# A change to a kernel

A Trainium2 kernel in raw Bass. Each change is traced through the code before it is run; then its result is given, and at the end why.

## The inputs

From the reference program:

~~~python
kernel_name = 'mk_macaron_d1_jaxref_r4_24a286'
~~~

The reference program's inputs, by name, type and shape:

~~~text
L0_attn_x: float32 [2, 2048, 256]
L0_attn_Wq: float32 [256, 256]
L0_attn_bq: float32 [256]
L0_attn_Wk: float32 [256, 256]
L0_attn_bk: float32 [256]
L0_attn_Wv: float32 [256, 256]
L0_attn_bv: float32 [256]
L0_attn_Wo: float32 [256, 256]
L0_attn_bo: float32 [256]
L0_ffn_gate_w: float32 [16, 256]
L0_ffn_Wg: float32 [16, 512, 256]
L0_ffn_Wu: float32 [16, 512, 256]
L0_ffn_Wd: float32 [16, 256, 512]
L0_ffn_Ws_g: float32 [512, 256]
L0_ffn_Ws_u: float32 [512, 256]
L0_ffn_Ws_d: float32 [256, 512]
~~~

## The kernel

This version passes the check below. Parts that the changes do not touch are left out, as marked.

~~~python
from contextlib import ExitStack
import numpy as np
B, S, D = 2, 2048, 256
N = B * S
P = 128
NT = N // P
TPB = S // P
NQ = NT // 4
E, F = 16, 512
CAP = S * 2 // E
H, HD = 16, 16
VW = HD + 1
DC = D // P
FC = F // P
ROW = D + E
WQ = 16
EPS = 1e-5
# ... lines 18 to 24 stand in the diff
BIASED = 62
TURNED = 16
NBITS = 30
# ... lines 28 to 32 left out
class Signal:
    def __init__(self, sem, by):
        self.sem, self.by, self.base, self.total = sem, by, 0, 0
    def part(self, ins, amount):
        ins.then_inc(self.sem, amount)
        self.total += amount
    def done(self, ins):
        self.part(ins, self.by)
    def bump(self, eng):
# ... lines 42 to 48 stand in the diff
class Steps:
    def __init__(self, sem, names):
        self.sem, self.names, self.K = sem, names, len(names)
        self.at = {n: k for k, n in enumerate(names)}
# ... lines 53 to 57 left out
    def wait(self, eng, name, i, d=0):
        v = self.value(name, i, d)
        if isinstance(v, int) and v <= 0:
            return
        eng.wait_ge(self.sem, v)
    def done(self, ins, name):
        assert self.names[self.next] == name, (self.names[self.next], name)
        self.next = (self.next + 1) % self.K
        ins.then_inc(self.sem, 1)
    def skip(self, eng, i, names):
        first = self.at[names[0]]
        v = i * self.K + first
        if v > 0:
            eng.wait_ge(self.sem, v)
# ... lines 72 to 74 left out
        eng.sem_inc(self.sem, len(names))
# ... lines 76 to 82 left out
class Program:
    def __init__(self, nc, ins, out):
        import concourse.bass as bass
        from concourse import mybir
        self.nc, self.bass, self.ins, self.out = nc, bass, ins, out
# ... lines 88 to 90 left out
        def dram(name, shape):
            return nc.dram_tensor(name, shape, self.f32, kind="Internal").ap()
        self.x1 = dram("x_after_ffn1", [N, D])
# ... lines 94 to 96 left out
        self.shift = dram("shift", [B * H, 2, S])
    def counter(self, name, by=1):
        if name not in self.signals:
            self.signals[name] = Signal(self.own.sem(name), by)
        return self.signals[name]
    def region(self, st, name, size):
        at = self.nc.sbuf_base + -self.nc.sbuf_base % 32
        st.sb(name, [P, size // 4])
        assert self.nc.sbuf_base == at + size
        return lambda n_, shape, dt, off=0: self.nc.alloc_sbuf_tensor_at(
            f"{name}_{n_}_{self.nc.next_id()}", shape, dt, offset=at + off)
    def settle(self, eng):
        eng.sem_inc(self.settled, 1)
    def scope(self):
        st = ExitStack()
        nc = self.nc
        tag = f"{nc.next_id()}_"
        st.sb = lambda name, shape, dt=self.f32: st.enter_context(nc.sbuf_tensor(tag + name, shape, dt))
        st.ps = lambda name, shape, dt=self.f32: st.enter_context(nc.psum_tensor(tag + name, shape, dt))
        st.sem = lambda name: st.enter_context(nc.semaphore(tag + name))
        st.steps = lambda name, names: Steps(st.sem(name), names)
# ... lines 118 to 120 left out
    def load_stack(self, eng, dst, a, b, head, sem):
        tab, ds = self.head_rows(a, b), self.bass.ds
        for lo, n in ((0, 2 * HD), (2 * HD, HD)) if a == 0 else ((0, HD), (HD, 2 * HD)):
            eng.dma_start(dst[lo:lo + n, :].bitcast(self.f32), tab[0:n, ds(head - b * H, 1), :]).then_inc(sem, 16)
# ... lines 125 to 128 left out
    def load_constants(self, st):
        nc, ALU = self.nc, self.ALU
        self.ident = st.sb("ident", [P, P])
        self.tri = st.sb("tri", [P, P], self.bf16)
        self.ones = st.sb("ones", [P, P], self.bf16)
        self.ones32 = st.sb("ones32", [P, P])
        G = P // WQ
        route = st.sb("route", [P, P + G + 8 + 1 + B * E + P])
# ... lines 137 to 141 left out
        self.same_expert = route[:, P + G + 9 + B * E:]
        self.bits = st.sb("bits", [P, NBITS], self.i32)
        self.powers = st.sb("powers", [P, NBITS])
# ... lines 145 to 154 stand in the diff
            s_in, s_id, s_gate, s_cast = self.own.sem("in"), self.own.sem("ident_in"), self.own.sem("gate_in"), self.own.sem("cast")
            @blk.sync
            def _(sp):
                def load_x(q):
                    self.counter(f"x{q}", 16).done(sp.dma_start(self.first_x[:, q, :, :], self.ins["x"].rearrange("(q t p) d -> q p t d", t=4, p=P)[q]))
                load_x(0)
                sp.dma_start(self.ident[:, :], self.ins["c_ident"]).then_inc(s_id, 16)
                sp.dma_start(raw[:, :], self.ins["c_masks"]).then_inc(s_in, 16)
                sp.dma_start(self.bits[:, :], self.ins["c_bits"]).then_inc(s_in, 16)
                sp.dma_start(gate[:, :, :], self.ins["gate_wT"].rearrange("(c p) e -> p c e", p=P)).then_inc(s_gate, 16)
                sp.dma_start(route[:, :], self.ins["c_route"]).then_inc(s_id, 16)
                for q in range(1, EARLY):
# ... lines 167 to 169 left out
            def _(g):
                for tt in range(TPB):
                    g.memset(self.tile_of[:, tt, :], float(tt))
            @blk.vector
            def _(dve):
                dve.memset(self.ones32[:, :], 1.0)
                dve.memset(self.eps[:, :], EPS)
                dve.memset(self.gate[:, :, :].bitcast(self.f32), 0.0).then_inc(s_cast, 1)
                dve.wait_ge(s_in, 32)
                for k, m in enumerate((self.tri, self.ones)):
                    dve.tensor_copy(m[:, :], raw[:, k * P:(k + 1) * P])
# ... lines 181 to 183 left out
                at = 3 * 2 * E
                dve.tensor_copy(self.gate[:, :, at:at + E], gate[:, :, :]).then_inc(s_cast, 1)
                dve.wait_ge(s_cast, 2)
# ... lines 187 to 193 stand in the diff
        KN = 6
        with self.scope() as t, nc.Block() as blk:
            KB = 1024
            region = lambda name, size: self.region(t, name, size)
            base = nc.sbuf_base + -nc.sbuf_base % 32
            assert base == self.stage_at
            weights_at = [region("weights0", 24 * KB)]
            raw = [t.sb("raw_g", [P, DC, F]), t.sb("raw_u", [P, DC, F])]
            columns_at = [region(f"columns{h}", 32 * KB) for h in range(2)]
            raw.append(t.sb("raw_d", [P, FC, D]))
            assert nc.sbuf_base == base + XQ_AT
            hidden_at = region("hidden", 32 * KB)
            weights_at.append(region("weights1", 24 * KB))
            XT = [columns_at[h]("XT", [P, J, DC, W], f32r) for h in range(2)]
            wts = [weights_at[k]("wts", [P, 6, DC * F], f32r) for k in range(2)]
            xn_all = weights_at[0]("xn", [P, KN, 4, D], f32)
            hT = [hidden_at(f"hT{h}", [P, 2, FC, W], f32r, 16 * KB * h) for h in range(2)]
            xq_all = hidden_at("xq", [P, J, 4, D], f32)
            gl, hf = t.sb("gl", [P, 2, W]), t.sb("hf", [P, 2, W])
            eo = t.sb("eo", [P, 2, 4, D])
# ... lines 214 to 218 left out
            st6, mv = t.sb("st6", [P, 2, 4, 6]), t.sb("mv", [P, 2, 4, 2])
            std, rstd, shift = (t.sb(n_, [P, 2, 4]) for n_ in ("std", "rstd", "shift"))
# ... lines 221 to 233 left out
            pG, pU = (lambda b: pGU[:, b, :]), (lambda b: pGU[:, 2 + b, :])
# ... lines 235 to 238 left out
            def xq(q):
                return held(q) if ready else (self.first_x if q < first else xq_all)[:, q, :, :]
            def xn(q):
# ... lines 242 to 249 left out
            s_x = [sig(f"x{q}", 16) for q in range(J)]
# ... lines 251 to 254 left out
            s_so = [sig(f"shared_out{k}", 16) for k in range(2)]
            s_rows = [sig(f"gathered{k}", 64) for k in range(2)]
            s_sc = [sig(f"scattered{k}", 64) for k in range(2)]
            s_lg, s_lgT = sig("pe_lg"), sig("act_lgT")
            s_LT, s_L, s_turned, s_T, s_G, s_U, s_D, s_tot, s_rpe = (sig("pe_" + n_) for n_ in
                ("LT", "L", "rows", "T", "G", "U", "D", "tot", "route"))
            s_std, s_xn, s_xh, s_ex, s_gelu, s_hh, s_wh = (sig("act_" + n_) for n_ in
                ("std", "xn", "xh", "ex", "gelu", "hh", "wh"))
            s_st6, s_mv, s_rstd, s_shift, s_xl, s_soft, s_rowed, s_mul, s_hl, s_ev, s_wl, s_wt, s_dif, s_cnt, s_v, s_go, s_hot, s_idx = (
# ... lines 264 to 270 left out
            TE = TPB * E
# ... lines 272 to 277 left out
            hi, lo = t.sb("hi", [P, B * TE], bf16), t.sb("lo", [P, B * TE], bf16)
# ... lines 279 to 405 left out
            tv, xv, ov = quads(self.table[:, 0:D]), quads(x), quads(out)
# ... lines 407 to 413 left out
            def _(sp):
                def load_x(q):
                    s_x[q].done(sp.dma_start(xq(q), xv[q]))
                def load_weight(e, w):
                    s_wl.wait(sp, 3 * (e - 1) + w + 1)
                    s_raw[w].done(sp.dma_start(raw[w][:, :, :], expert_src[w][e]))
                def load_residual(d):
                    s_so[d % 2].wait(sp, d // 2)
# ... lines 422 to 433 left out
                for w in range(3):
                    s_wls.wait(sp, w + 1)
                    s_raw[w].done(sp.dma_start(raw[w][:, :, :], expert_src[w][0]))
                with nc.allow_non_contiguous_dma(reason="64-byte rows"):
                    for b in range(B):
                        for j in range(4):
                            s_scores.part(sp.dma_start(self.table[:, D:ROW].rearrange("(b j t p) e -> b j p t e", b=B, t=4, p=P)[b][j],
# ... lines 441 to 444 left out
                    load_weight(1, w)
                for d in range(4, J):
                    load_residual(d)
# ... lines 448 to 457 stand in the diff
                    if q >= ready:
                        t_.wait_ge(*s_xn.at(q - ready + 1))
# ... lines 460 to 465 left out
                    for j in range(4):
                        for c in range(DC):
                            m = t_.transpose(pT(q, c)[:, j * P:(j + 1) * P], xn(q)[:, j, c * P:(c + 1) * P], self.ident[:, :])
                    s_LT.done(m)
                def logits(q):
                    t_.wait_ge(*s_xl.at(2 * (q + 1)))
                    b, r = q // 4, q % 4
                    for c in range(DC):
# ... lines 474 to 490 left out
                def gu(s, f, hook={}):
                    i = s - 1
                    n, k, col = 4 * i + f, slot(i), column(i)
                    if f == 0:
# ... lines 495 to 497 left out
                        else:
                            s_wl.wait(t_, 3 * (i - J) + 2)
# ... lines 500 to 509 left out
                def rows_down(d, q, c, to):
                    k = slot(d)
                    rows_ = slice(q * P, (q + 1) * P)
                    return self.product3(t_, to, hT[0][:, d % 2, c, rows_], hT[1][:, d % 2, c, rows_],
                                         weight(k, 2, 0)[:, c, :], weight(k, 2, 1)[:, c, :], c == 0, c == FC - 1)
                def down(s, h, hook={}):
                    d = s - 2
                    if h == 0:
# ... lines 518 to 520 left out
                        else:
                            s_wl.wait(t_, 3 * (d - J) + 3)
# ... lines 523 to 532 left out
                def last_down(d):
                    t_.wait_ge(*s_hl.at(4 * d + FC - 1))
                    s_wl.wait(t_, 3 * (d - J) + 3)
# ... lines 536 to 544 left out
                def turn(item, c):
                    if c == 0:
                        s_rows[item % 2].wait(t_, (item - J) // 2 + 1)
                    if item > J:
                        s_xl.wait(t_, 2 * (item - 1) + c + 1)
# ... lines 550 to 579 left out
                for s in range(J + 1, NI + 2):
                    if s <= NI:
                        gu(s, 0)
                        gu(s, 1)
                    if s < NI:
                        turn(s, 0)
                        turn(s, 1)
                    if s > NI:
                        last_down(NI - 1)
                    elif s > J + 1:
                        down(s, 0)
                        down(s, 1)
# ... lines 592 to 597 stand in the diff
                    n = q - ready
                    a.wait_ge(*s_mv.at(n + 1))
                    s_rstd.wait(a, n - 1)
                    s_std.done(a.activation(std[:, n % 2, :], mv[:, n % 2, :, 1], ACT.Sqrt, bias=self.eps[:, :]))
                def normalize(q):
                    n = q - ready
                    a.wait_ge(*s_shift.at(n + 1))
                    if ready:
# ... lines 606 to 609 left out
                    for j in range(4):
                        m = a.activation(xn(q)[:, j, :], xq(q)[:, j, :], ACT.Identity, bias=shift[:, n % 2, j:j + 1],
                                         scale=rstd[:, n % 2, j:j + 1])
                    s_xn.done(m)
                def columns(q):
                    a.wait_ge(*s_LT.at(q + 1))
                    for c in range(DC):
                        s_xh.done(a.activation(XT[0][:, q, c, :], pT(q, c), ACT.Copy))
                def gathered(item):
                    s_U.wait(a, 4 * (item - 1))
                    for c in range(DC):
                        s_T.wait(a, 2 * (item - J) + c + 1)
# ... lines 622 to 630 left out
                def hidden(s, f):
# ... lines 632 to 637 left out
                    if f == 0:
                        s_D.wait(a, 2 * (i - 1))
                    s_hh.done(a.activation(hT[0][:, i % 2, f, :], hf[:, f % 2, :], ACT.Copy))
                def split(item, w):
                    s_raw[w].wait(a, item - J + 2)
# ... lines 643 to 646 left out
                    elif w < 2:
                        s_U.wait(a, 4 * (item - 1))
                    else:
                        s_D.wait(a, 2 * (item - 1))
# ... lines 651 to 682 left out
                a.wait_ge(*s_xn.at(J - ready))
                for s in range(1, NI + 1):
                    if s == J + 1:
                        gathered(J)
                    if J < s < NI:
# ... lines 688 to 692 left out
                        split(J, s - 1)
                    if J < s < NI:
                        gathered(s)
# ... lines 696 to 701 stand in the diff
                    n = q - ready
                    if not ready:
                        v.wait_ge(*s_x[q].at(1))
                    s_mv.wait(v, n - 1)
                    for j in range(4):
                        m = v.bn_stats(st6[:, n % 2, j, :], xq(q)[:, j, :])
                    s_st6.done(m)
                    v.wait_ge(*s_st6.at(n + 1))
                    s_std.wait(v, n - 1)
                    s_shift.wait(v, n - 1)
                    self.settle(v)
                    for j in range(4):
                        m = v.bn_aggr(mv[:, n % 2, j, :], st6[:, n % 2, j, :])
                    s_mv.done(m)
                def scale(q):
                    n = q - ready
                    v.wait_ge(*s_std.at(n + 1))
                    s_xn.wait(v, n - 1)
                    s_rstd.done(v.reciprocal(rstd[:, n % 2, :], std[:, n % 2, :]))
                    v.wait_ge(*s_rstd.at(n + 1))
                    s_shift.done(v.scalar_tensor_tensor(shift[:, n % 2, :], mv[:, n % 2, :, 0], -1.0, rstd[:, n % 2, :],
                                                        ALU.mult, ALU.mult))
                def low_columns(q):
                    for c in range(DC):
                        v.wait_ge(*s_xh.at(2 * q + c + 1))
                        s_xl.done(v.tensor_tensor(XT[1][:, q, c, :], pT(q, c), XT[0][:, q, c, :].bitcast(f32), ALU.subtract))
# ... lines 728 to 775 left out
                def gathered(item):
                    for c in range(DC):
                        v.wait_ge(*s_xh.at(2 * item + c + 1))
                        s_xl.done(v.tensor_tensor(XT[1][:, column(item), c, :], turned(c),
                                                  XT[0][:, column(item), c, :].bitcast(f32), ALU.subtract))
                def evacuate(s, h):
                    d = s - 2
                    k = d % 2
                    if h == 0:
                        if d < J:
                            v.wait_ge(*s_res[k].at(d // 2 + 1))
                        else:
                            s_so[k].wait(v, J // 2)
                            s_sc[k].wait(v, (d - J) // 2)
                            s_wt.wait(v, d - J + 1)
                    v.wait_ge(*s_D.at(2 * d + h + 1))
# ... lines 792 to 798 left out
                def evacuate_last(d):
                    k = d % 2
                    s_sc[k].wait(v, (d - J) // 2)
# ... lines 802 to 806 left out
                def gate_weights(item):
                    s_ev.wait(v, 2 * (item - 1))
                    col = xr[:, item % 2, :, :].rearrange("p q w -> p w q")[:, D + item - J:D + item - J + 1, :]
                    s_wt.done(v.tensor_copy(wt[:, item % 2, :].unsqueeze(1), col))
                def split(item, w):
                    s_wh.wait(v, 3 * (item - J + 1) + w + 1)
# ... lines 813 to 881 left out
                for s in range(J + 1, NI + 2):
# ... lines 883 to 889 left out
                    if s < NI:
                        gathered(s)
                        split(s, 1)
                    if s > NI:
                        evacuate_last(NI - 1)
# ... lines 895 to 897 left out
                    if s < NI:
                        gate_weights(s)
                        split(s, 2)
                    if s <= NI:
                        mul(s, 2)
# ... lines 903 to 908 stand in the diff
                    k, e = item % 2, item - J
                    if e >= 2:
                        s_T.wait(g, 2 * (e - 1))
                        s_wt.wait(g, e - 1)
                    self.settle(g)
                    rows_ = idx[:, e, :, :].rearrange("p b h -> p (b h)")
                    for q in range(4):
                        s_rows[k].part(g.indirect_dma_start(xr[:, k, q, :], None, self.table[:, :],
                                                            bass.IndirectOffsetOnAxis(rows_[:, q:q + 1], 0)), 16)
                def scatter(item):
                    k, e = item % 2, item - J
                    if e == 0:
                        for n_ in range(2):
                            s_so[n_].wait(g, J // 2)
                    else:
                        s_sc[1 - k].wait(g, (e - 1) // 2 + 1)
                    rows_ = idx[:, e, :, :].rearrange("p b h -> p (b h)")
                    for q in range(4):
                        if item == NI - 1:
                            g.wait_ge(*s_evq.at(q + 1))
                            self.settle(g)
# ... lines 930 to 937 stand in the diff
                        s_wh.done(g.tensor_copy(weight(1, w, 0), raw[w][:, :, :]))
                    s_wh.wait(g, w + 1)
                    n = weight(1, w, 0).shape[1] // 2
                    for half in range(2):
                        part = slice(half * n, (half + 1) * n)
                        m = g.tensor_tensor(weight(1, w, 1)[:, part, :], raw[w][:, part, :], weight(1, w, 0)[:, part, :].bitcast(f32),
                                            ALU.subtract)
                    s_wls.done(m)
                for q in range(ready, J):
                    if ready:
                        split_shared(q - ready)
                    g.wait_ge(*s_xn.at(q - ready + 1))
                    if not ready and q >= KN:
                        s_stored[q % KN].wait(g, 1)
                    s_stored[ring(q)].done(g.dma_start(tv[q], xn(q)))
                    if not ready and 3 <= q <= 5:
# ... lines 954 to 966 left out
                for s in range(J + 1, NI + 2):
                    if J + 1 < s + 1 < NI and s > J:
# ... lines 969 to 971 left out
        for made in self.signals.values():
            made.base = made.total
    def projections(self, st, x):
        nc, ALU, ACT, bass, AX = self.nc, self.ALU, self.ACT, self.bass, self.AX
# ... lines 976 to 992 stand in the diff
            half = [both[:, :, h, :, :] for h in range(2)]
            squares = t.sb("squares", [P, 6, W], bf16)
            norm, top = t.sb("norm", [P, J // 2]), t.sb("top", [P, 1])
            best, prod = t.sb("best", [1, 2]), t.sb("prod", [1, 1])
            zero, warm = self.sq_at("zero", [B * H, 512], f32), t.sb("warm", [1, 1])
            pX = t.ps("pX", [P, DC, W])
            pQ = t.ps("pQ", [P, 3, W])
# ... lines 1000 to 1014 stand in the diff
            s_clear = self.s_clear
            xv = x.rearrange("(q t p) d -> q p t d", t=4, p=P)
            @blk.sync
# ... lines 1018 to 1024 stand in the diff
                        sp.wait_ge(*s_lo.at(n + 1))
                    else:
                        sp.wait_ge(*s_last.at(n - POOL_LOW + 1))
                    bb, cc = q // (J // B), q % (J // B)
# ... lines 1029 to 1036 stand in the diff
                        load(k + 1)
                    part = slice(k * W, (k + 1) * W)
                    s_trig[min(k, 1)].done(sp.dma_start(trig[:, :, part], self.ins["c_rope"][:, :, part]))
                sp.wait_ge(*s_clear.at(1))
                s_zero.done(sp.dma_start(self.shift.rearrange("h c (k s) -> h (c k) s", s=512),
                                         zero[:, :].unsqueeze(1).to_broadcast([B * H, 2 * S // 512, 512])))
                load(3)
                for q in range(J):
                    if q + 4 < J:
                        load(q + 4)
                    for half_ in range(2):
                        store(2 * q + half_)
                        if (q, half_) in HEAD_AFTER:
                            hh = HEAD_AFTER.index((q, half_))
                            sp.wait_ge(*s_clear.at(3))
                            sp.wait_ge(*s_zero.at(1))
# ... lines 1053 to 1055 left out
            def _(t_):
                def turn(q):
                    t_.wait_ge(*s_xn.at(q + 1))
                    for c in range(DC):
                        s_xl.wait(t_, 2 * (q - 1) + c + 1)
                        for j in range(4):
                            m = t_.transpose(pX[:, c, j * P:(j + 1) * P], xn[:, q % 2, j, c * P:(c + 1) * P], self.ident[:, :])
                        s_T.done(m)
# ... lines 1064 to 1070 stand in the diff
                        m = self.product3(t_, pQ[:, n % 3, :], w[0][:, c, cols], w[1][:, c, cols],
                                          xT[0][:, q % 2, c, :], xT[1][:, q % 2, c, :], c == 0, c == DC - 1)
# ... lines 1073 to 1079 stand in the diff
                            t_.matmul(pQ[:, 0, :], w[h][:, c, cols], xT[0][:, 0, c, :], start=(c, h) == (0, 0), stop=False)
                    for c in range(DC):
                        t_.wait_ge(*s_xl.at(c + 1))
                        m = t_.matmul(pQ[:, 0, :], w[0][:, c, cols], xT[1][:, 0, c, :], start=False, stop=c == DC - 1)
                    s_Q.done(m)
                def values(q):
                    for r in range(2):
                        s_ve.wait(t_, 2 * (q - 1) + r + 1)
                        for j in range(2):
                            tok = slice((2 * r + j) * P, (2 * r + j + 1) * P)
                            for c in range(DC):
                                m = self.product3(t_, pV[:, r, j, :], xT[0][:, q % 2, c, tok], xT[1][:, q % 2, c, tok],
                                                  w[0][:, c, 2 * D:], w[1][:, c, 2 * D:], c == 0, c == DC - 1)
                        s_V.done(m)
                def norms(q):
                    t_.wait_ge(*s_sq.at(4 * (q + 1)))
                    s_norm.wait(t_, q // 2)
                    for a_ in range(2):
                        at = 64 * a_ + 32 * (q % 2)
# ... lines 1099 to 1106 stand in the diff
                        m = t_.transpose(pX[:, c, j * P:(j + 1) * P], xn[:, 0, j, c * P:(c + 1) * P], self.ident[:, :])
                        if j == 3:
                            s_T.done(m)
# ... lines 1110 to 1123 left out
                norms(J - 1)
                t_.wait_ge(*s_top.at(1))
                s_tt.done(t_.transpose(pN[0:1, 0:P], top[:, :], self.ident[:, :]))
# ... lines 1127 to 1141 stand in the diff
                def columns(q):
                    s_V.wait(a, 2 * (q - 1))
                    for c in range(DC):
                        a.wait_ge(*s_T.at(2 * q + c + 1))
                        s_xh.done(a.activation(xT[0][:, q % 2, c, :], pX[:, c, :], ACT.Copy))
                def square(n):
                    a.wait_ge(*s_turn.at(n + 1))
                    s_N.wait(a, (n - 6) // 4 + 1)
                    a.wait_ge(*s_c.at(1))
                    s_sq.done(a.activation(squares[:, n % 6, :], pQ[:, n % 3, :], ACT.Square, bias=bias[:, n % 4:n % 4 + 1]))
                def high(n):
                    a.wait_ge(*(s_y.at(n + 1) if n < 2 * J - 1 else s_last_y.at(1)))
                    self.s_rows[n % KS].wait(a, n // KS)
                    s_hi.done(a.activation(half[0][:, n % KS, :, :], turns[n % 3][:, 0:2, :], ACT.Copy))
                def value(q):
                    for r in range(2):
                        a.wait_ge(*s_V.at(2 * q + r + 1))
                        dst = self.vres[:, 4 * q + 2 * r:4 * q + 2 * r + 2, 0:H * VW].rearrange("p t (h w) -> p t h w", w=VW)
                        a.wait_ge(*s_clear.at(2))
# ... lines 1161 to 1170 stand in the diff
                    square(4 * q + 1)
                    if q >= 1:
                        high(2 * q - 1)
                    if q + 2 < J:
                        deviation(q + 2)
                    if q + 1 < J:
                        columns(q + 1)
# ... lines 1178 to 1182 left out
                    value(q)
                high(2 * J - 1)
                a.activation(warm[:, :], self.eps[0:1, :], ACT.Exp)
# ... lines 1186 to 1211 stand in the diff
                    for c in range(DC):
                        v.wait_ge(*s_xh.at(2 * q + c + 1))
                        s_xl.done(v.tensor_tensor(xT[1][:, q % 2, c, :], pX[:, c, :], xT[0][:, q % 2, c, :].bitcast(f32), ALU.subtract))
                def rotate(n):
                    q, u, k = n // 4, n % 2, n // 2 % 3
                    v.wait_ge(*s_Q.at(n + 1))
                    v.wait_ge(*s_c.at(1))
                    if n < 4 * (S // W):
                        v.wait_ge(*(s_trig[1].at(S // W - 1) if q else s_trig[0].at(1)))
                    s_lo.wait(v, n // 2 - 2)
                    at = (q % (J // B)) * W
                    for to, cs in ((u, 0), (3 - u, 1)):
                        m = v.scalar_tensor_tensor(turns[k][:, to, :], pQ[:, n % 3, :], bias[:, n % 4:n % 4 + 1],
                                                   trig[:, cs, at:at + W], ALU.add, ALU.mult)
                    s_turn.done(m)
                def largest(q):
                    v.wait_ge(*s_N.at(q + 1))
                    s_norm.done(v.tensor_reduce(norm[:, q // 2:q // 2 + 1], pN[:, :], AX.X, ALU.max))
                s_set.done(v.memset(head_of[:, :], 0.0))
# ... lines 1231 to 1241 stand in the diff
                    if q + 2 < J:
                        statistics(q + 2)
                        scale(q + 2)
                    if q + 1 < J:
                        low_columns(q + 1)
# ... lines 1247 to 1250 left out
                def low(n):
                    v.wait_ge(*s_hi.at(n + 1))
                    s_last.done(v.tensor_tensor(half[1][:, n % KS, :, :], turns[n % 3][:, 0:2, :],
                                                half[0][:, n % KS, :, :].bitcast(f32), ALU.subtract))
                k = (2 * J - 1) % 3
                s_turn.wait(v, 4 * J)
                v.tensor_tensor(turns[k][:, 0, :], turns[k][:, 0, :], turns[k][:, 2, :], ALU.subtract)
                s_last_y.done(v.tensor_tensor(turns[k][:, 1, :], turns[k][:, 1, :], turns[k][:, 3, :], ALU.add))
# ... lines 1259 to 1264 left out
                s_flag.done(v.tensor_reduce(best[:, :], pN[0:1, 0:P].rearrange("p (a h) -> p a h", a=2), AX.X, ALU.max))
                v.wait_ge(*s_flag.at(1))
                s_flag.done(v.tensor_tensor(prod[:, :], best[:, 0:1], best[:, 1:2], ALU.mult))
                v.wait_ge(*s_flag.at(2))
                s_flag.done(v.tensor_scalar(self.unsafe[:, :], prod[:, :], SAFE_NORMS, None, ALU.is_gt))
                low(POOL_LOW + 2)
# ... lines 1271 to 1280 stand in the diff
                s_clear.done(g.memset(heads[:, :, :, HD:HD + 1], 1.0))
                s_clear.done(g.memset(self.sk[:, 0, :, :].bitcast(f32), 1.0))
                def turned(n):
                    k = n % 3
                    g.wait_ge(*s_turn.at(2 * (n + 1)))
                    g.tensor_tensor(turns[k][:, 0, :], turns[k][:, 0, :], turns[k][:, 2, :], ALU.subtract)
                    s_y.done(g.tensor_tensor(turns[k][:, 1, :], turns[k][:, 1, :], turns[k][:, 3, :], ALU.add))
                def low(n):
                    g.wait_ge(*s_hi.at(n + 1))
                    s_lo.done(g.tensor_tensor(half[1][:, n % KS, :, :], turns[n % 3][:, 0:2, :],
                                              half[0][:, n % KS, :, :].bitcast(f32), ALU.subtract))
# ... lines 1292 to 1295 left out
    def load_projection_weights(self, sp):
        s_w = self.counter("proj_w", 16)
        s_w.done(sp.dma_start(self.qkv_raw[:, :, 0:2 * D], self.ins["WqkT"].rearrange("(c p) f -> p c f", p=P)))
        s_w.done(sp.dma_start(self.qkv_raw[:, :, 2 * D:], self.ins["WvT"].rearrange("(c p) f -> p c f", p=P)))
    def exact_shift(self):
        nc, ALU, ACT, bass, AX = self.nc, self.ALU, self.ACT, self.bass, self.AX
        KR, NEG = 3 * HD, -1e30
        OFF = S - P
        with self.scope() as t, nc.Block() as blk:
# ... lines 1305 to 1316 left out
            s_ld, s_st, s_go = self.own.sem("load"), self.own.sem("store"), self.own.sem("go")
            s_mask, s_ident, s_again = self.own.sem("mask"), self.own.sem("ident"), self.own.sem("again")
# ... lines 1319 to 1328 left out
            def _(sp):
                def run(sp):
# ... lines 1331 to 1334 left out
                    def head(b, h):
# ... lines 1336 to 1338 left out
                        dve_h.wait(sp, "lo", h)
# ... lines 1340 to 1343 left out
                    for h in range(4):
                        sp.dma_start(self.shift_rows(0, h), self.shift[h]).then_inc(s_again, 16)
# ... lines 1346 to 1348 left out
            def _(g):
# ... lines 1350 to 1356 left out
            def _(v):
# ... lines 1358 to 1381 left out
            def _(t_):
                def run(t_):
                    t_.wait_ge(s_mask, 2)
                    t_.wait_ge(s_ident, 1)
                    def head(b, h):
                        with t_.Fori(0, TPB) as q:
                            dve_t.wait(t_, "query", h * TPB + q)
# ... lines 1389 to 1394 left out
                        dve_t.wait(t_, "max", h * TPB + (TPB - 1))
# ... lines 1396 to 1398 left out
    def load_head(self, sp, g, hh, cols, loaded):
        k, pair, base = g % 2, hh // 2, 64 * (hh % 2)
# ... lines 1401 to 1411 left out
        at = 64 * (hh % 2) + 3 * HD
# ... lines 1413 to 1415 left out
    def attention(self, x, out):
        nc, ALU, ACT, bass = self.nc, self.ALU, self.ACT, self.bass
        f32, f32r, sig = self.f32, self.f32r, self.counter
# ... lines 1419 to 1424 left out
        with self.scope() as t, nc.Block() as blk:
# ... lines 1426 to 1432 left out
            st6, mv = t.sb("st6", [P, 4, 6]), t.sb("mv", [P, 4, 2])
            var, half_var, root, square, shift = (t.sb(n_, [P, 4]) for n_ in ("var", "half_var", "root", "square", "shift"))
            seed = t.sb("seed", [P, 4], self.i32)
            wo = [t.sb(f"wo{h}", [P, DC, D], f32r) for h in range(2)]
            bias, bias_v = t.sb("bias", [P, D]), t.sb("bias_v", [P, DC])
            turned_at = self.region(t, "turned", 4 * 1024)
            yT = [turned_at(f"yT{h}", [P, 512], f32r, 2048 * h) for h in range(2)]
            raw = turned_at("raw", [P, DC, D], f32)
# ... lines 1441 to 1476 left out
            first = {j: min(n for n, i_ in enumerate(items) if i_[0] == j) for j in range(len(blocks))}
# ... lines 1478 to 1544 left out
            s_w, s_b = sig("attn_w", 16), sig("attn_bias", 16)
# ... lines 1546 to 1554 left out
            s_copy, s_rs, s_y, s_yq, s_free, s_yT, s_wh, s_xb = (sig("attn_dve_" + n_) for n_ in
# ... lines 1556 to 1560 left out
            def _(sp):
# ... lines 1562 to 1604 left out
            def _(t_):
# ... lines 1606 to 1659 left out
                def project(m_, c, r):
                    t_.wait_ge(*s_wh.at(2))
                    k, n_ = split_no[m_, c], place[m_, c, r]
# ... lines 1663 to 1666 left out
                    else:
                        s_free.wait(t_, n_)
# ... lines 1669 to 1689 left out
            def _(a):
# ... lines 1691 to 1704 left out
            def _(g):
# ... lines 1706 to 1718 left out
            def _(v):
                blocks_of = lambda a_: a_.rearrange("p (k d) -> p k d", d=2 * HD)
                flat = lambda a_: a_.rearrange("p k d -> p (k d)")
                def turn(j, part=slice(0, 512)):
                    v.wait_ge(*s_O.at(final[j] + 1))
                    s_y.wait(v, j)
# ... lines 1725 to 1739 left out
                def split(m, c, part=slice(0, 512), again=0):
# ... lines 1741 to 1744 left out
                    v.wait_ge(*s_y.at(last_of(m, c) + 1 + again))
# ... lines 1746 to 1756 left out
                def add(m, c, r):
# ... lines 1758 to 1769 left out
                def statistics(m):
                    v.wait_ge(*s_free.at(place[m, 1, 1] + 1))
                    for j in range(4):
                        i = v.bn_stats(st6[:, j, :], mine_of(m)[:, j, :])
                    link(i)
                    self.settle(v)
                    for j in range(4):
                        i = v.bn_aggr(mv[:, j, :], st6[:, j, :])
                    link(i)
# ... lines 1779 to 1793 left out
                for n in range(NW):
# ... lines 1795 to 1800 left out
                    if n == 60:
                        v.wait_ge(*s_w.at(1))
                        s_wh.done(v.tensor_copy(wo[0][:, :, :], raw[:, :, :]))
                        v.wait_ge(*s_wh.at(1))
# ... lines 1805 to 1825 left out
    def attn(self, x, out):
        sig = self.counter
        with self.scope() as st:
            assert nc_at(self.nc) == self.stage_at
            self.sq_at, self.sk_at = (self.region(st, n_, 32 * 1024) for n_ in ("sq", "sk"))
            self.sq = self.sq_at("rows", [P, 2, 2, S], self.f32r)
            self.sk = self.sk_at("rows", [P, 2, 2, S], self.f32r)
            self.s_clear = sig("pool_clear")
            self.vres = st.sb("vres", [P, NT, H * VW + 16])
            self.rows_at = self.region(st, "rows", 32 * 1024)
            assert nc_at(self.nc) == self.stage_at + XQ_AT + 32 * 1024
            self.unsafe = st.sb("unsafe", [1, 1], self.i32)
# ... lines 1838 to 1840 left out
            self.projections(st, x)
            self.exact_shift()
            self.attention(x, out)
def build(nc, ins, out):
    prog = Program(nc, ins, out)
# ... lines 1846 to 1852 stand in the diff
    a = {k: np.asarray(v) for k, v in inputs.items()}
    p = np.arange(P)
    same = (p[:, None] % E == p[None, :] % E) & (p[:, None] // (P // B) == p[None, :] // (P // B))
    masks = np.concatenate([p[:, None] <= p[None, :], np.ones((P, P))], 1).astype(np.float32)
# ... lines 1857 to 1864 left out
    by_half = lambda w: w.reshape(H, 2, HF, -1).transpose(1, 2, 0, 3).reshape(D, -1)
# ... lines 1866 to 1883 left out
def kernel(**inputs):
# ... lines 1885 to 1889 left out
    ins = {n: nc.dram_tensor(n, a.shape, mybir.dt.from_np(a.dtype), kind="ExternalInput").ap()
# ... lines 1891 to 1895 left out
~~~

## The check

Each version is built for the chip and then run in the instruction-level simulator with its race detector on. The run must end, and the outputs must be finite and agree with the reference within bounds. A version can fail by a data race, a semaphore race, a deadlock, NaN or inf, wrong values, a read of memory that it has not written, or a refusal by the build. The simulator fills memory that was never written with NaN and refuses most reads of bytes that still belong to an earlier tile.

## Change 1, to the kernel above

~~~diff
--- before.py
+++ after.py
@@ -18,7 +18,8 @@
 SAFE_NORMS = 14000.0
 XQ_AT = 100 * 1024
 EARLY = 2
-WARM = 32
+WARM = 64
+LEAD_AT = 16 * 1024
 QKV_AT = 216 * 1024
 AHEAD, READY = 4, 5
 LOADS = 30
@@ -42,7 +43,7 @@
         eng.sem_inc(self.sem, self.by)
         self.total += self.by
     def at(self, n):
-        return self.sem, self.base + n * self.by
+        return self.sem, self.base + int(n * self.by)
     def wait(self, eng, n):
         if n > 0:
             eng.wait_ge(*self.at(n))
@@ -145,10 +146,14 @@
         self.gate = st.sb("gate", [P, DC, 7 * 2 * E], self.f32r)
         self.eps = st.sb("eps", [P, 1])
         self.tile_of = st.sb("tile_of", [P, TPB, E], self.bf16)
+        self.lead = st.sb("lead", [P, 2, 4])
         self.settled = st.sem("settled")
         self.stage_at = nc.sbuf_base + -nc.sbuf_base % 32
         self.first_x = nc.alloc_sbuf_tensor_at("first_x", [P, EARLY, 4, D], self.f32, offset=self.stage_at + XQ_AT)
         self.xn_ahead = nc.alloc_sbuf_tensor_at("xn_ahead", [P, AHEAD, 4, D], self.f32, offset=self.stage_at)
+        self.lead_w = [nc.alloc_sbuf_tensor_at(f"lead_w{h}", [P, DC, 3 * D], self.f32r, offset=self.stage_at + LEAD_AT + h * DC * 3 * D * 4)
+                       for h in range(2)]
+        self.lead_x = nc.alloc_sbuf_tensor_at("lead_x", [P, 4, D], self.f32, offset=self.stage_at + LEAD_AT + 2 * DC * 3 * D * 4)
         self.qkv_raw = nc.alloc_sbuf_tensor_at("qkv_raw", [P, DC, 3 * D], self.f32, offset=QKV_AT)
         with self.scope() as t, nc.Block() as blk:
             raw, gate = t.sb("raw", [P, 2 * P]), t.sb("gate_raw", [P, DC, E])
@@ -187,7 +192,7 @@
                 dve.tensor_tensor(self.gate[:, :, at + E:at + 2 * E], gate[:, :, :], self.gate[:, :, at:at + E].bitcast(self.f32),
                                   ALU.subtract).then_inc(s_cast, 1)
                 dve.wait_ge(s_cast, 3)
-    def ffn(self, x, out, first=0, ready=0, following=None):
+    def ffn(self, x, out, first=0, ready=0, lead=False):
         nc, ALU, ACT, AX, bass = self.nc, self.ALU, self.ACT, self.AX, self.bass
         f32, f32r, bf16 = self.f32, self.f32r, self.bf16
         J, NI, W = NQ, NQ + E, 4 * P
@@ -448,10 +453,15 @@
                 for e in range(2, E):
                     for w in range(3):
                         load_weight(e, w)
-                if following:
-                    following(sp)
+                if lead:
+                    self.load_projection_weights(sp)
+                    s_wl.wait(sp, 3 * E)
+                    for k in range(2):
+                        s_so[k].wait(sp, J // 2 + 1)
+                    self.counter("proj_x_first", 16).done(sp.dma_start(self.lead_x[:, :, :], ov[0]))
                 for k in range(2):
-                    s_sc[k].wait(sp, E // 2)
+                    s_sc[k].wait(sp, E // 2 - k / 2)
+                    s_so[k].wait(sp, J // 2 + 1)
             @blk.tensor
             def _(t_):
                 def turn_x(q):
@@ -592,6 +602,10 @@
                     if s <= NI:
                         gu(s, 2)
                         gu(s, 3)
+                if lead:
+                    for _ in range(WARM):
+                        t_.matmul(pG(0)[:, 0:TPB * E], self.ones[:, :], self.tile_of[:, :, :].rearrange("p t e -> p (t e)"),
+                                  start=True, stop=True)
             @blk.scalar
             def _(a):
                 def deviation(q):
@@ -696,6 +710,13 @@
                         split(s, 2)
                     hidden(s, 2)
                     hidden(s, 3)
+                if lead:
+                    s_D.wait(a, 2 * (NI - 1))
+                    s_wl.wait(a, 3 * E)
+                    self.counter("proj_w", 16).wait(a, 2)
+                    s_wh.done(a.activation(self.lead_w[0][:, :, :], self.qkv_raw[:, :, :], ACT.Copy))
+                    s_mv.wait(a, J + 1)
+                    s_std.done(a.activation(std[:, J % 2, :], mv[:, J % 2, :, 1], ACT.Sqrt, bias=self.eps[:, :]))
             @blk.vector
             def _(v):
                 def statistics(q):
@@ -903,6 +924,28 @@
                         mul(s, 3)
                         low(s, 2)
                         low(s, 3)
+                if lead:
+                    self.counter("proj_w", 16).wait(v, 2)
+                    s_wh.wait(v, 3 * E + 1)
+                    s_wl.done(v.tensor_tensor(self.lead_w[1][:, :, :], self.qkv_raw[:, :, :], self.lead_w[0][:, :, :].bitcast(f32),
+                                              ALU.subtract))
+                    self.counter("proj_x_first", 16).wait(v, 1)
+                    s_mv.wait(v, J)
+                    for j in range(4):
+                        m = v.bn_stats(st6[:, J % 2, j, :], self.lead_x[:, j, :])
+                    s_st6.done(m)
+                    s_st6.wait(v, J + 1)
+                    s_std.wait(v, J)
+                    self.settle(v)
+                    for j in range(4):
+                        m = v.bn_aggr(mv[:, J % 2, j, :], st6[:, J % 2, j, :])
+                    s_mv.done(m)
+                    s_std.wait(v, J + 1)
+                    s_rstd.done(v.reciprocal(self.lead[:, 0, :], std[:, J % 2, :]))
+                    s_rstd.wait(v, J + 1)
+                    s_shift.done(v.scalar_tensor_tensor(self.lead[:, 1, :], mv[:, J % 2, :, 0], -1.0, self.lead[:, 0, :],
+                                                        ALU.mult, ALU.mult))
+                    s_shift.wait(v, J + 1)
             @blk.gpsimd
             def _(g):
                 def gather(item):
@@ -930,8 +973,12 @@
                         elif q % 2 == 0:
                             g.wait_ge(*s_ev.at(2 * item + q // 2 + 1))
                             self.settle(g)
-                        s_sc[k].part(g.indirect_dma_start(out, bass.IndirectOffsetOnAxis(rows_[:, q:q + 1], 0), eo[:, k, q, :],
-                                                          None, compute_op=ALU.add), 16)
+                        sent = g.indirect_dma_start(out, bass.IndirectOffsetOnAxis(rows_[:, q:q + 1], 0), eo[:, k, q, :],
+                                                    None, compute_op=ALU.add)
+                        if item == NI - 1 and q < 2:
+                            s_so[q].done(sent)
+                        else:
+                            s_sc[k].part(sent, 16)
                 def split_shared(w):
                     if ready:
                         s_raw[w].wait(g, 1)
@@ -976,17 +1023,19 @@
         f32, f32r, bf16, sig = self.f32, self.f32r, self.bf16, self.counter
         J, W, KS = NQ, 4 * P, ROWS_RING
         with self.scope() as t, nc.Block() as blk:
-            w = [t.sb(f"w{h}", [P, DC, 3 * D], f32r) for h in range(2)]
-            raw = self.qkv_raw
+            w = self.lead_w
             trig = t.sb("trig", [P, 2, S])
             bias = t.sb("bias", [P, 4])
             head_of = t.sb("head_of", [P, 32], bf16)
-            xq = t.sb("xq", [P, 3, 4, D])
+            xq_ring = t.sb("xq", [P, 2, 4, D])
+            xq = lambda q: xq_ring[:, q % 3 - 1, :, :] if q % 3 else self.lead_x[:, :, :]
             xn = t.sb("xn", [P, 2, 4, D])
             st6, mv = t.sb("st6", [P, 2, 4, 6]), t.sb("mv", [P, 2, 4, 2])
             std, rstd, shift = (t.sb(n_, [P, 2, 4]) for n_ in ("std", "rstd", "shift"))
+            rstd_of = lambda q: rstd[:, q % 2, :] if q else self.lead[:, 0, :]
+            shift_of = lambda q: shift[:, q % 2, :] if q else self.lead[:, 1, :]
             xT = [self.sk_at(f"xT{h}", [P, 2, DC, W], f32r, (16 + 8 * h) * 1024) for h in range(2)]
-            turn_pair = self.sq_at("turns", [P, 2, 4, W], f32, 16 * 1024)
+            turn_pair = t.sb("turn_pair", [P, 2, 4, W])
             turn_last = t.sb("turns", [P, 4, W])
             turns = [turn_pair[:, 0, :, :], turn_pair[:, 1, :, :], turn_last[:, :, :]]
             both = self.rows_at("halves", [P, KS, 2, 2, W], f32r)
@@ -1000,15 +1049,14 @@
             pV = t.ps("pV", [P, 2, 2, D])
             pN = t.ps("pN", [P, W])
             s_x = [sig(f"proj_x{k}", 16) for k in range(3)]
-            s_w, s_c, s_zero = sig("proj_w", 16), sig("proj_const", 16), sig("proj_zero", 16)
+            s_c, s_zero = sig("proj_const", 16), sig("proj_zero", 16)
             s_n0 = sig("proj_act_first")
-            s_x0 = [sig(f"proj_x_first{j}", 16) for j in range(2)]
             s_trig = [sig("proj_trig_first", 16), sig("proj_trig", 16)]
             s_T, s_Q, s_V, s_N, s_tt = (sig("proj_pe_" + n_) for n_ in ("T", "Q", "V", "N", "top"))
             s_std, s_xn, s_xh, s_sq, s_hi, s_ve = (sig("proj_act_" + n_) for n_ in ("std", "xn", "xh", "sq", "hi", "v"))
             s_set, s_st6, s_mv, s_rstd, s_shift, s_xl, s_turn, s_norm, s_top, s_flag = (
                 sig("proj_dve_" + n_) for n_ in ("set", "stats", "mv", "rstd", "shift", "xl", "turn", "norm", "top", "flag"))
-            s_wh, s_wl, s_y, s_lo = (sig("proj_pool_" + n_) for n_ in ("wh", "wl", "y", "lo"))
+            s_y, s_lo = (sig("proj_pool_" + n_) for n_ in ("y", "lo"))
             s_last, s_last_y = sig("proj_dve_lo"), sig("proj_dve_y")
             POOL_LOW = 2 * J - 3
             HEAD_AFTER = ((4, 0), (4, 1), (5, 0), (5, 1))
@@ -1018,7 +1066,7 @@
             def _(sp):
                 def load(q):
                     s_xn.wait(sp, q - 2)
-                    s_x[q % 3].done(sp.dma_start(xq[:, q % 3, :, :], xv[q]))
+                    s_x[q % 3].done(sp.dma_start(xq(q), xv[q]))
                 def store(n):
                     q, a_ = n // 2, n % 2
                     if n < POOL_LOW:
@@ -1029,8 +1077,6 @@
                     dst = self.qk[a_].rearrange("(b n p) s -> b p n s", n=4, b=B)[bb]
                     from_ = both[:, n % KS, :, :, :].rearrange("p h u w -> p (h u) w").bitcast(f32)
                     self.s_rows[n % KS].done(sp.dma_start(dst[:, :, cc * W:(cc + 1) * W], from_))
-                for j in range(2):
-                    s_x0[j].done(sp.dma_start(xq[:, 0, 2 * j:2 * j + 2, :], xv[0][:, 2 * j:2 * j + 2, :]))
                 s_c.done(sp.dma_start(bias[:, :], self.ins["b_rows"]))
                 for k in range(S // W):
                     if k < 2:
@@ -1064,7 +1110,6 @@
                 def rows(n):
                     q, k = n // 4, n % 4
                     t_.wait_ge(*s_xl.at(2 * (q + 1)))
-                    t_.wait_ge(*s_wl.at(1))
                     s_sq.wait(t_, n - 2)
                     for c in range(DC):
                         cols = slice(k * P, (k + 1) * P)
@@ -1073,7 +1118,6 @@
                     s_Q.done(m)
                 def first_rows():
                     cols = slice(0, P)
-                    t_.wait_ge(*s_wl.at(1))
                     for c in range(DC):
                         t_.wait_ge(*s_xh.at(c + 1))
                         for h in range(2):
@@ -1099,8 +1143,6 @@
                         for u in range(2):
                             m = t_.matmul(pN[at:at + 32, :], head_of[:, :], squares[:, (4 * q + 2 * a_ + u) % 6, :], start=u == 0, stop=u == 1)
                     s_N.done(m)
-                for _ in range(WARM):
-                    t_.matmul(pN[:, 0:TPB * E], self.ones[:, :], self.tile_of[:, :, :].rearrange("p t e -> p (t e)"), start=True, stop=True)
                 for j in range(4):
                     t_.wait_ge(*(s_n0.at(j + 1) if j < 3 else s_xn.at(1)))
                     for c in range(DC):
@@ -1127,15 +1169,15 @@
             @blk.scalar
             def _(a):
                 def deviation(q):
-                    a.wait_ge(*s_mv.at(q + 1))
-                    s_rstd.wait(a, q - 1)
+                    a.wait_ge(*s_mv.at(q))
+                    s_rstd.wait(a, q - 2)
                     s_std.done(a.activation(std[:, q % 2, :], mv[:, q % 2, :, 1], ACT.Sqrt, bias=self.eps[:, :]))
                 def normalize(q):
-                    a.wait_ge(*s_shift.at(q + 1))
+                    s_shift.wait(a, q)
                     s_T.wait(a, 2 * (q - 1))
                     for j in range(4):
-                        m = a.activation(xn[:, q % 2, j, :], xq[:, q % 3, j, :], ACT.Identity, bias=shift[:, q % 2, j:j + 1],
-                                         scale=rstd[:, q % 2, j:j + 1])
+                        m = a.activation(xn[:, q % 2, j, :], xq(q)[:, j, :], ACT.Identity, bias=shift_of(q)[:, j:j + 1],
+                                         scale=rstd_of(q)[:, j:j + 1])
                         if q == 0 and j < 3:
                             s_n0.done(m)
                     s_xn.done(m)
@@ -1161,10 +1203,9 @@
                         for j in range(2):
                             m = a.activation(dst[:, j, :, 0:HD], pV[:, r, j, :].rearrange("p (h w) -> p h w", w=HD), ACT.Copy)
                         s_ve.done(m)
-                deviation(0)
                 normalize(0)
+                columns(0)
                 deviation(1)
-                columns(0)
                 normalize(1)
                 for q in range(J):
                     square(4 * q)
@@ -1186,26 +1227,23 @@
             @blk.vector
             def _(v):
                 def statistics(q):
-                    if q > 0:
-                        s_x[q % 3].wait(v, q // 3 + (q % 3 > 0))
-                    s_mv.wait(v, q - 1)
+                    s_x[q % 3].wait(v, q // 3 + (q % 3 > 0))
+                    s_mv.wait(v, q - 2)
                     for j in range(4):
-                        if q == 0:
-                            v.wait_ge(*s_x0[j // 2].at(1))
-                        m = v.bn_stats(st6[:, q % 2, j, :], xq[:, q % 3, j, :])
+                        m = v.bn_stats(st6[:, q % 2, j, :], xq(q)[:, j, :])
                     s_st6.done(m)
-                    v.wait_ge(*s_st6.at(q + 1))
-                    s_std.wait(v, q - 1)
-                    s_shift.wait(v, q - 1)
+                    v.wait_ge(*s_st6.at(q))
+                    s_std.wait(v, q - 2)
+                    s_shift.wait(v, q - 2)
                     self.settle(v)
                     for j in range(4):
                         m = v.bn_aggr(mv[:, q % 2, j, :], st6[:, q % 2, j, :])
                     s_mv.done(m)
                 def scale(q):
-                    v.wait_ge(*s_std.at(q + 1))
+                    v.wait_ge(*s_std.at(q))
                     s_xn.wait(v, q - 1)
                     s_rstd.done(v.reciprocal(rstd[:, q % 2, :], std[:, q % 2, :]))
-                    v.wait_ge(*s_rstd.at(q + 1))
+                    v.wait_ge(*s_rstd.at(q))
                     s_shift.done(v.scalar_tensor_tensor(shift[:, q % 2, :], mv[:, q % 2, :, 0], -1.0, rstd[:, q % 2, :],
                                                         ALU.mult, ALU.mult))
                 def low_columns(q):
@@ -1231,11 +1269,9 @@
                 v.wait_ge(*s_set.at(1))
                 with nc.allow_low_precision(reason="zeros and ones"):
                     s_set.done(v.tensor_reduce(head_of[:, 0:H], self.ident[:, :].rearrange("p (w h) -> p h w", h=H), AX.X, ALU.add))
-                statistics(0)
-                scale(0)
+                low_columns(0)
                 statistics(1)
                 scale(1)
-                low_columns(0)
                 for q in range(J):
                     rotate(4 * q)
                     rotate(4 * q + 1)
@@ -1271,10 +1307,6 @@
                 v.wait_ge(*s_flag.at(3))
             @blk.gpsimd
             def _(g):
-                g.wait_ge(*s_w.at(0))
-                s_wh.done(g.tensor_copy(w[0][:, :, :], raw[:, :, :]))
-                g.wait_ge(*s_wh.at(1))
-                s_wl.done(g.tensor_tensor(w[1][:, :, :], raw[:, :, :], w[0][:, :, :].bitcast(f32), ALU.subtract))
                 s_clear.done(g.memset(zero[:, :], 0.0))
                 g.memset(self.vres[:, :, H * VW:], 0.0)
                 heads = self.vres[:, :, 0:H * VW].rearrange("p t (h w) -> p t h w", w=VW)
@@ -1846,7 +1878,7 @@
     with prog.scope() as st:
         prog.own, prog.signals = st, {}
         prog.load_constants(st)
-        prog.ffn(ins["x"], prog.x1, first=EARLY, following=prog.load_projection_weights)
+        prog.ffn(ins["x"], prog.x1, first=EARLY, lead=True)
         prog.attn(prog.x1, prog.x2)
         prog.ffn(prog.x2, out, ready=READY)
 def layout(inputs):
~~~

### Trace

1. Hunks in order.
- Constants: WARM becomes 64 and LEAD_AT = 16 KiB is new.
- `Signal.at` wraps `n * self.by` in `int`.
- `load_constants`: adds `lead` [P,2,4], and fixed-address `lead_w[0..1]` and `lead_x` from `stage_at + LEAD_AT`.
- `ffn` signature: `following` becomes `lead`.
- SP tail: weight load, a load of `lead_x` from `ov[0]`, and final waits on `s_sc` and `s_so`.
- PE tail: 64 warm matmuls into `pG(0)`.
- ACT tail: `lead_w[0]` from `qkv_raw`, then one extra `std`.
- DVE tail: `lead_w[1]`, statistics, `lead`.
- Pool scatter: the last item's q 0 and 1 count on `s_so`.
- `projections`: drops its own `w`, its first x load, `deviation(0)`, `statistics(0)`, `scale(0)` and the Pool weight split; renumbers `s_mv`, `s_std`, `s_rstd`, `s_shift` and `s_st6` by one; moves `turn_pair` to its own tensor.
- `build`: `lead=True` for the first `ffn`.

2. Addresses relative to `stage_at`. Each `lead_w` is 2·768·4 = 6 KiB: `lead_w[0]` is 16–22 KiB, `lead_w[1]` 22–28, `lead_x` 28–32. In `ffn`, `weights0` is 0–24, `raw_g` 24–28, `raw_u` 28–32. So `lead_w[0]` lies on the last two 4 KiB slices of `weights0`, `lead_w[1]` on the last 2 KiB of it and on `raw_g`, and `lead_x` on `raw_u`. In `attn` all three lie in 16–32 KiB of the `sq` region, where `turns` was. `zero` takes only 0–2 KiB of it. `rows` is [P,2,2,S], so index 0 of its first free dim is 0–16 KiB. The head loads inside `projections` could not have used index 1 while `turns` was there, although the call itself (lines 1053 on) is left out.

3. Space in `projections`: minus 12 KiB for `w`, minus 4 KiB for one `xq` slot, plus 16 KiB for `turn_pair`: zero. `lead` adds 32 bytes. The total cannot be formed and growth is negligible.

4. Counts in scatter. J = 8, E = 16, NI = 24; the last item is 23, k = 1. `s_sc[1]` gets seven items of 64 plus two parts of 16 = 480. The SP waits `E // 2 - k / 2` = 7.5, and `int(7.5 * 64)` = 480. For k = 0, 8.0·64 = 512, items 8, 10 … 22. `s_so[0]` and `s_so[1]` each get four residual outputs plus one scatter, and the wait is 5. These agree. Could a wait for `s_so` at 4 be met by the scatter increment? `if e == 0` in scatter already waited for 4 on both before any scatter was sent, so the earlier increments have landed by then.

5. Does `lead_x` load rows still being written? `ov[0]` is tokens 0–511, in batch 0. `rows_` flattens `p b h`, so q 0 and 1 are batch 0 and q 2 and 3 batch 1, whose rows are 2048 and up if the indices (left out) are global. The chain `s_sc[1 - k].wait(g, (e - 1) // 2 + 1)` puts every earlier item's scatter before item 23's. The SP waits for both item 23 parts of batch 0. What may still fly is q 2 and 3, on other rows. How the detector views an indirect destination is not shown, so this stays a small doubt.

6. Overwrites on the ACT side. Slots: the shared weights are `weight(1, ...)`, items alternate, and by parity item 22 is slot 0 and item 23 slot 1 (the body of `slot` is left out). ACT waits `s_D.wait(a, 2 * (NI - 1))` = 46, the downs of items 0–22, so slot 0 is free. `raw_g` and `raw_u` are free once `s_wl` is 48; the SP and ACT wait for that.

7. Now the DVE reading `lead_w[0]`. The writer is ACT:
`s_wh.done(a.activation(self.lead_w[0][:, :, :], self.qkv_raw[:, :, :], ACT.Copy))`
The reader is
`s_wh.wait(v, 3 * E + 1)` and then `v.tensor_tensor(self.lead_w[1]..., self.lead_w[0]...)`.
What number does the writer's increment have? Shared weights: `split_shared` waits `s_wh.wait(g, w + 1)` for w = 0, 1, 2 before it reads `weight(1, w, 0)`, so `s_wh` counts three for the shared weights. Experts: `split` on DVE waits `3 * (item - J + 1) + w + 1`, giving 4 for item 8 w 0, 28 for item 16 w 0, 49 for item 23 w 0 and 51 for item 23 w 2. The lead copy is therefore the 52nd increment. The new wait is for 3·16 + 1 = 49, exactly the count of item 23's first high part.

8. Is the ordering supplied elsewhere? DVE has already passed 51 in `split(23, 2)`, so the wait for 49 does nothing. `self.counter("proj_w", 16).wait(v, 2)` only says the raw weights have landed. `evacuate_last(NI - 1)` depends on PE's last down; the printed waits there are `s_hl` (DVE's) and `s_wl` (DVE's). The hidden values that feed it come from ACT instructions ahead of the lead copy in ACT's stream, and those do not cover a later one. DVE's next wait on ACT's tail, `s_std.wait(v, J + 1)`, comes after the read. The big-picture page of the Trainium skill says engines run in parallel and synchronise only through semaphores, so nothing orders the read after the write.

9. Which values would be read? ACT may start once item 22's downs are done, while DVE arrives after item 23's, so in one timing the bytes may well be right. A late copy would give old weight bytes of slot 0. Either way the pair is unordered.

10. The same question for `s_wl`: the lead increment is the 49th and nobody printed waits for 49. `proj_w` has two DMAs and the wait is 2. `s_mv`, `s_std`, `s_rstd`, `s_shift`: J are made in the first `ffn` (ready = 0), and the lead ones are number J + 1; the waits say J + 1. `std[:, J % 2, :]` is slot 0, whose earlier reader is a DVE reciprocal in program order before the new `bn_aggr` that ACT waits for.

11. Warm matmuls: `pG(0)` was last read for item 23 f = 2. `last_down` waits `s_hl` up to `4 * d + FC - 1`, which covers f = 2, so the reads are past.

12. `projections`: `normalize(0)` reads `lead` and `lead_x`, written in the previous block. ACT runs `normalize(0)`, `columns(0)`, `deviation(1)`; DVE runs `low_columns(0)`, `statistics(1)`. `low_columns` needs only `s_xh`, `deviation(1)` needs `s_mv.at(1)`, so there is no cycle. `statistics(3)` waits `s_x[0]` at 1, the first `proj_x0` load, and `load(3)` into `lead_x` waits `s_xn` 1. The counts shifted by one agree.

13. Weighing: the certain fault is step 7, an off-by-three wait that leaves ACT's write of `lead_w[0]` and DVE's read unordered on every schedule. The scatter doubt of step 5 is of the same kind but weaker. The forecast is that the race detector will report a data race on `lead_w[0]` in the first `ffn`.

Verdict before the run: it fails with a data race (chance of passing: 5 in 100).

### Result

The version failed with a data race.

~~~text
RaceCondition: Single-core race (core 0)
READ(lead_w0_52) without proper synchronization with prior op WRITE(lead_w0_52) which is Activation instruction #336, but this READ is only synchronized with Activation instructions through #335.
Prior Instruction I-4327 : ACT Activation wait:S[49_proj_w]>=32 out=[dt.float32r@lead_w0_52_set:[[1536, 128], [1, 1536]]] in=[dt.float32@qkv_raw_55_set:[[1536, 128], [1, 1536]], 0, 1, 0] func=ActivationFunctionType.Copy  update:S[49_act_wh]++1
Current Instruction I-5967 : DVE TensorTensor wait:S[49_act_wh]>=49 out=[dt.float32r@lead_w1_53_set:[[1536, 128], [1, 1536]]] in=[dt.float32@qkv_raw_55_set:[[1536, 128], [1, 1536]], dt.float32@lead_w0_52_set:[[1536, 128], [1, 1536]]] op=AluOpType.subtract  update:S[49_dve_wl]++1
~~~

## Trying a fix

Step 7 found this. The message's `S[49_act_wh]>=49` on DVE's I-5967 admits item 23's first high part, while ACT's I-4327, instruction #336, makes increment 52; so this wait does not cover #336, and the message says "only through #335". The wait must name 3·E + 4 = 52. No other printed wait repeats the slip.

~~~diff
--- before.py
+++ after.py
@@ -927,5 +927,5 @@
                 if lead:
                     self.counter("proj_w", 16).wait(v, 2)
-                    s_wh.wait(v, 3 * E + 1)
+                    s_wh.wait(v, 3 * E + 4)
                     s_wl.done(v.tensor_tensor(self.lead_w[1][:, :, :], self.qkv_raw[:, :, :], self.lead_w[0][:, :, :].bitcast(f32),
                                               ALU.subtract))
~~~

Three shared copies, 48 expert copies and the lead copy make 52, so DVE's read of `lead_w[0]` now follows ACT's write. ACT's waits before that copy name `s_D` 46, `s_wl` 48 and `proj_w`, none of which needs DVE's lead subtraction, so no cycle arises. What remains is a fault hidden so far: left-out PSUM use of `last_down` under the warm matmuls, or the renumbered counts of `projections`. These look sound, so passing is likely. Chance of passing: 85 in 100.

The patched version passed the check.

The pass confirms that a wait for 52 closes the race on `lead_w[0]`; the patched version was not run on a chip. The wait for 49 does not by itself reach #335: ACT makes increment 51 before `hidden(s, 2)` and `hidden(s, 3)` of the last pass, so other waits of DVE must carry it that far, and none reaches #336. The patch cures the fault and adds no order beyond the read's own dependency, giving up only the unordered overlap. The forecast's "Three shared copies" rests partly on left-out lines: with `ready=0` their producer is not printed, though the printed waits fit it. No other printed place needs mending.

## Why change 1 failed

A counting wait by itself orders its reader after a write only if its target cannot be reached without the write's own increment or a later one that is ordered after the write; the rule comes from the code's `wait_ge`. Before the change, Pool made both halves of the weights, counted the first on a counter of its own, `proj_pool_wh`, and waited `s_wh.at(1)` before the second.

A chip could be harmed. The Trainium skill's big-picture page calls unsynced access to the same memory a real hazard. DVE could subtract against old bytes and produce a wrong `lead_w[1]`; not run.

The trace in hindsight. Step 7 decided it, and step 8 showed that no printed wait covers the gap. The counts that decide are 49 and 52 on `s_wh`. The recounts of the other numbers hold: 480 and 512 for `s_sc`, 5 for `s_so`, 46 for `s_D`, 48 for `s_wl`.

Step 5's doubt about `lead_x` against scatter parts still in flight is settled for the simulator: the patched version keeps those lines and passes. That says nothing about a chip. Step 6 rested on the left-out body of `slot`. Step 11's pairing of `pG(0)` with f = 2 rests on a left-out bank choice. Step 2 left the head loads' destination open; the pass settles that for the simulator.

To carry over. When a change appends an increment to a counter that earlier loops already raise, count every earlier producer, including ones on another engine, and check that the new wait's target is at least the new writer's ordinal and can be reached, unless another chain of waits already orders the read after the write.
